# A change to a kernel

A Trainium2 kernel in raw Bass. Each change is traced through the code before it is run; then its result is given, and at the end why.

## The kernel

This version passes the check below. Parts that the changes do not touch are left out, as marked.

~~~python
from contextlib import ExitStack
import numpy as np
import concourse.bass as bass
from concourse import mybir
F32 = mybir.dt.float32
F32R = mybir.dt.float32r
I32 = mybir.dt.int32
ALU = mybir.AluOpType
ACT = mybir.ActivationFunctionType
TABLES = 26
FEATURES = TABLES + 1
SLOTS = 32
COLUMNS = 14
PAIR_PARTS = 4
HOT = (0, 2, 1, 7, 13, 16, 19, 21, 23, 25)
HOT_PARTS = (10, 10, 8, 8, 8, 8, 8, 8, 8, 8)
STEPS = ((0, 8, 2), (0, 0, 8), (1, 8, 2), (1, 0, 8)) + tuple((n, 0, 8) for n in range(2, len(HOT)))
STEP_PARTS = 8
GATHERED = tuple(i for i in range(TABLES) if i not in HOT)
UNIT, BLOCK = 32, 64
TOGETHER = 4
GROUPS = len(GATHERED) // TOGETHER
UNITS_PER_TILE = 4
GATHERS = UNITS_PER_TILE * GROUPS
RING = 4
TURN_EARLY = {5 + u: u for u in range(7)}
EARLY = len(TURN_EARLY)
WARM = (4, 4, 4, 2)
FEATURE_OF = (0, *(1 + i for i in HOT), *(1 + i for i in GATHERED))
# ... lines 30 to 42 left out
FREE_ROWS = ((27, 5, 0, 4), (59, 5, 0, 4), (91, 5, 0, 3), (123, 3, 0, 3), (64, 64, 3, 1))
def dense_places():
    return [(p, i) for row, rows, part, parts in FREE_ROWS for p in range(row, row + rows) for i in range(part, part + parts)]
def pieces():
    whole = [(n * BLOCK, BLOCK) for n in range(7)]
    return whole + [(7 * BLOCK, UNIT), (7 * BLOCK + UNIT, UNIT)]
PIECES = pieces()
def pieces_through(sample):
    return sum(first + count <= sample for first, count in PIECES)
def dlrm_program(nc, ids, gathered_tables, hot_ids, hot_tables, dense_t, w_pairs, w_again, w2, columns, last_rows, late_rows, y):
    dim, batch = dense_t.shape
    P = 128
    tiles, units, blocks = batch // P, batch // UNIT, batch // BLOCK
    tile_blocks, quads = P // BLOCK, BLOCK // 4
    hidden1, hidden2 = w_pairs.shape[2], w2.shape[1]
    n1, n2 = hidden1 // P, hidden2 // P
    n_hot = len(HOT)
    table_ring, ids_ring, unit_ring = 6, 6, 8
    n_steps = len(STEPS)
    hot_list = [(n, c) for n, (of, first, count) in enumerate(STEPS) for c in range(count)]
    act_share = [i for i, (n, c) in enumerate(hot_list) if c == 5]
    assert GROUPS == 4 and len(GATHERED) % TOGETHER == 0 and hidden1 == 512 and 1 + n_hot + len(GATHERED) == FEATURES
    with ExitStack() as ctx:
        def sbuf(name, shape, dt=F32):
            return ctx.enter_context(nc.sbuf_tensor(name, shape, dt))
        def psum(name, shape):
            return ctx.enter_context(nc.psum_tensor(name, shape, F32))
        def sem(name):
            return ctx.enter_context(nc.semaphore(name))
        ids_sb = sbuf("ids_sb", [P, tiles + 1, GATHERS], I32)
        row_at = sbuf("row_at", [P, tiles, GATHERS], I32)
        rows = sbuf("rows", [P, unit_ring, GROUPS, dim])
        whole_t = sbuf("whole_t", [P, 1 + n_hot, batch])
        features_t = sbuf("features_t", [P, RING * BLOCK, SLOTS])
        pairs = sbuf("pairs", [P, 2, 2, PAIR_PARTS, P])
        late_sb = sbuf("late_sb", [P, PAIR_PARTS], I32)
        w_pairs_sb = sbuf("w_pairs_sb", [P, PAIR_PARTS, hidden1])
        w_again_sb = sbuf("w_again_sb", [P, PAIR_PARTS, hidden1])
        w2_sb = sbuf("w2_sb", [P, n1, hidden2])
        b1_sb = sbuf("b1_sb", [P, n1])
        last_rows_sb = sbuf("last_rows_sb", [P, 2, hidden2])
        hidden1_t = sbuf("hidden1_t", [P, n1, P])
        biased2 = sbuf("biased2", [P, 2, hidden2])
        weighed2 = sbuf("weighed2", [P, 2, hidden2])
        y_columns = sbuf("y_columns", [P, tiles])
        y_rows = sbuf("y_rows", [tiles, P])
        ident = sbuf("ident", [P, P])
        row_ids = sbuf("row_ids", [P, 2, max(HOT_PARTS)])
# ... lines 91 to 98 left out
        layer1_ps = psum("layer1_ps", [P, 512])
        layer2_ps = psum("layer2_ps", [P, 512])
        ids_in, dense_in, rows_found = sem("ids_in"), sem("dense_in"), sem("rows_found")
        hot_ids_in = [sem(f"hot_ids_in{n}") for n in range(n_hot)]
        hot_in = [sem(f"hot_in{n}") for n in range(n_steps)]
        weights_in, pair_weights_in = sem("weights_in"), sem("pair_weights_in")
        w_summed, start_zeroed = sem("w_summed"), sem("start_zeroed")
        w_banked = sem("w_banked")
        ident_zeroed, ident_made, row_ids_made = sem("ident_zeroed"), sem("ident_made"), sem("row_ids_made")
        hi_made, hi_banked, lo_made, distance_made = sem("hi_made"), sem("hi_banked"), sem("lo_made"), sem("distance_made")
        one_hot_dve, one_hot_act = sem("one_hot_dve"), sem("one_hot_act")
        step_used, whole_made = sem("step_used"), sem("whole_made")
        dense_joined = [sem(f"dense_joined{t}") for t in range(tiles)]
        rows_in = [sem(f"rows_in{u}") for u in range(units)]
        first_ids_in = sem("first_ids_in")
        last_rows_in = sem("last_rows_in")
        turned, placed = sem("turned"), sem("placed")
        whole_placed, first_placed = sem("whole_placed"), sem("first_placed")
        gram_done, pairs_act, pairs_dve, folded = sem("gram_done"), sem("pairs_act"), sem("pairs_dve"), sem("folded")
        layer1_done, layer1_out = sem("layer1_done"), sem("layer1_out")
        layer2_done, layer2_biased = sem("layer2_done"), sem("layer2_biased")
        y_out, y_turned, y_copied, y_stored = sem("y_out"), sem("y_turned"), sem("y_copied"), sem("y_stored")
        n_pair_loads, n_other_loads = 2, 4
        slots = features_t[:, :, :].rearrange("p b s -> p s b")
        first_gathered = 1 + n_hot
        def ring_at(n):
            return n % RING * BLOCK
        flat_features = features_t[:, :, :].rearrange("p b s -> p (b s)")
        def turned_at(u):
            return turn_ps[:, u % 2, :]
        def unit_columns(u):
            at = ring_at(u // 2) + u % 2 * UNIT
            return features_t[:, at:at + UNIT, first_gathered:FEATURES]
        def turned_unit(u):
            return turned_at(u).rearrange("p (b s) -> p b s", s=TOGETHER * GROUPS)
        last_turned = turned_at(units)[:, 0:UNIT * TOGETHER].rearrange("p (b s) -> p b s", s=TOGETHER)
        def pair_block(n, j, k):
            count = len(range(k, COLUMNS, 4))
            first, size = PIECES[n]
            b, nq = first % P + j, size // 4
            at = 2 * COLUMNS * (j % 2)
            src = gram_ps[32 * j:32 * j + FEATURES, n % 2, 0:nq, at:at + 2 * COLUMNS].rearrange("p q (h c) -> p q h c", h=2)
            src = src[:, :, :, k:k + 4 * (count - 1) + 1:4].rearrange("p q h i -> p h i q")
            return pairs[32 * k:32 * k + FEATURES, first // P % 2, :, 0:count, b:b + 4 * (nq - 1) + 1:4], src
        def quadrants_of_act(n):
            return (0,) if n == 7 else (0, 1)
        def hot_bank(n):
            return gram_ps[:, (n + n_hot) % 2, 0:quads // 2, :].rearrange("p q c -> p (q c)")
        banks = [layer1_ps[:, :], layer2_ps[:, :], gram_ps[:, 0, quads // 2:, :].rearrange("p q c -> p (q c)")]
        weight_banks = [layer1_ps[:, :], layer2_ps[:, :]]
        banked = [(n, c, min(count - c, 4)) for n, (of, first, count) in enumerate(STEPS) for c in range(0, count, 4)]
        def banked_before(n):
            return len([at for at in banked if at[0] < n])
        def columns_of(c, count):
            return slice(c * dim, (c + count) * dim)
        def row_id(n, c):
            of, first, count = STEPS[n]
            return row_ids[:, int(HOT_PARTS[of] != STEP_PARTS), first + c:first + c + 1]
        def last_of_table(n):
            return n + 1 == n_steps or STEPS[n + 1][0] != STEPS[n][0]
        def one_hot_at(i):
            n, c = hot_list[i]
            return one_hot[:, n % 2, c, :]
        def parts_made(n, of_act):
            return len([i for i, (m, c) in enumerate(hot_list) if m < n and (i in act_share) == of_act])
        layer1_at = [layer1_ps[:, m * P:(m + 1) * P] for m in range(n1)]
        layer2_at = [layer2_ps[:, h * hidden2:(h + 1) * hidden2] for h in range(2)]
        spare = gram_ps[:, 1, quads // 2:quads // 2 + 2, :].rearrange("p q c -> p (q c)")
        last_layer1_at = [layer1_ps[:, 0:P], turn_ps[:, 0, 0:P], turn_ps[:, 1, 0:P], spare]
        y_rows_at = layer1_ps[0:tiles, P:2 * P]
        def table_of(n):
            of, first, count = STEPS[n]
            at = (sum(HOT_PARTS[:of]) + first) * dim
            return hot_tables[:, at:at + count * dim]
        with nc.Block() as block:
            @block.sync
            def _(sp):
                sp.dma_start(ids_sb[:, 0:2, :], ids[:, 0:2, :]).then_inc(first_ids_in, 16)
                for n, (of, first, count) in enumerate(STEPS):
                    if n == 2:
                        sp.wait_ge(hot_in[0], 16)
                    if of != STEPS[n - 1][0] or n == 0:
                        if of >= ids_ring:
                            sp.wait_ge(one_hot_dve, parts_made(n - ids_ring + 1, False))
                            sp.wait_ge(one_hot_act, parts_made(n - ids_ring + 1, True))
                        sp.dma_start(hot_ids_sb[:, of % ids_ring, :], hot_ids[of:of + 1, :].broadcast_to([P, batch])).then_inc(hot_ids_in[of], 16)
                    if n >= table_ring:
                        sp.wait_ge(lo_made, banked_before(n - table_ring + 1))
                    if n >= 2:
                        sp.dma_start(table_sb[:, n % table_ring, 0:count * dim], table_of(n)).then_inc(hot_in[n], 16)
                    if n == 3:
                        sp.dma_start(ids_sb[:, 2:, :], ids[:, 2:, :]).then_inc(ids_in, 16)
                sp.dma_start(whole_t[:, 0, :], dense_t).then_inc(dense_in, 16)
                sp.dma_start(w_pairs_sb[:, :, :], w_pairs).then_inc(pair_weights_in, 16)
                sp.dma_start(w_again_sb[:, :, :], w_again).then_inc(pair_weights_in, 16)
                sp.dma_start(w2_sb[:, :, :], w2.rearrange("(c p) n -> p c n", p=P)).then_inc(weights_in, 16)
                sp.dma_start(last_rows_sb[:, :, :], last_rows.broadcast_to([P, 2, hidden2])).then_inc(weights_in, 16)
                def join_dense(t):
                    at = 0
                    for row, rows, part, parts in FREE_ROWS:
                        sp.dma_start(pairs[row:row + rows, t % 2, 0, part:part + parts, :],
                                     dense_t[at:at + rows * parts, t * P:(t + 1) * P].rearrange("(r i) b -> r i b", i=parts)
                                     ).then_inc(dense_joined[t], 16)
                        at += rows * parts
                sp.wait_ge(start_zeroed, 3)
                join_dense(0)
                join_dense(1)
                for t in range(tiles - 2):
                    sp.wait_ge(layer1_done, (t + 1) * n1)
                    join_dense(t + 2)
                sp.wait_ge(y_copied, 1)
                sp.dma_start(y.rearrange("(t p) o -> t (p o)", p=P), y_rows[:, :]).then_inc(y_stored, 16)
                sp.wait_ge(y_stored, 16)
            @block.gpsimd
            def _(pool):
                nc.gpsimd.memset(ident[:, :], 0.0).then_inc(ident_zeroed, 1)
                for kind, parts in enumerate((STEP_PARTS, max(HOT_PARTS))):
                    nc.gpsimd.iota(row_ids[:, kind, 0:parts], pattern=[[1, parts]], base=0, channel_multiplier=parts,
                                   allow_small_or_imprecise_dtypes=True).then_inc(row_ids_made, 1)
                pool.wait_ge(ident_zeroed, 1)
                nc.gpsimd.affine_select(out=ident[:, :], in_=ident[:, :], compare_op=ALU.not_equal, fill=1.0,
                                        base=0, pattern=[[-1, P]], channel_multiplier=1).then_inc(ident_made, 1)
                for t in range(tiles):
                    pool.wait_ge(rows_found, 1 + min(t, 1))
                    for h in range(UNITS_PER_TILE):
                        u = UNITS_PER_TILE * t + h
                        if unit_ring <= u < unit_ring + EARLY:
                            pool.wait_ge(step_used, [n for n, early in TURN_EARLY.items() if early == u - unit_ring][0] + 1)
                        elif u >= unit_ring + EARLY:
                            pool.wait_ge(turned, u - unit_ring - EARLY + 1)
                        for m in range(GROUPS):
                            at = h * GROUPS + m
                            pool.indirect_dma_start(rows[:, u % unit_ring, m, :], None, gathered_tables,
                                                    bass.IndirectOffsetOnAxis(ap=row_at[:, t, at:at + 1], axis=0)
                                                    ).then_inc(last_rows_in if t == tiles - 1 and at == GATHERS - 1
                                                               else rows_in[UNITS_PER_TILE * t + h], 16)
            @block.scalar
            def _(act):
                act.dma_start(table_sb[:, 0, 0:STEPS[0][2] * dim], table_of(0)).then_inc(hot_in[0], 16)
                act.dma_start(table_sb[:, 1, :], table_of(1)).then_inc(hot_in[1], 16)
                act.dma_start(b1_sb[:, :], columns).then_inc(weights_in, 16)
                act.dma_start(late_sb[:, :], late_rows).then_inc(weights_in, 16)
                def place_unit(u):
                    if u // 2 >= RING:
                        act.wait_ge(gram_done, u // 2 - RING + 1)
                    if u >= EARLY:
                        act.wait_ge(turned, u - EARLY + 1)
                    else:
                        act.wait_ge(step_used, [n for n, early in TURN_EARLY.items() if early == u][0] + 1)
                    act.copy(unit_columns(u), turned_unit(u)).then_inc(placed, 1)
                def place_last_unit():
                    u, most = units - 1, TOGETHER * (GROUPS - 1)
                    act.wait_ge(gram_done, u // 2 - RING + 1)
                    act.wait_ge(turned, u - EARLY + 1)
                    act.copy(unit_columns(u)[:, :, 0:most], turned_unit(u)[:, :, 0:most]).then_inc(placed, 1)
                    act.wait_ge(turned, u - EARLY + 2)
                    act.copy(unit_columns(u)[:, :, most:], last_turned).then_inc(placed, 1)
                def act_part(n):
                    at = [hot_list[i][0] for i in act_share].index(n)
                    return at, act_share[at]
                def distance_part(n):
                    of = STEPS[n][0]
                    at, i = act_part(n)
                    act.wait_ge(hot_ids_in[of], 16)
                    if at >= 2:
                        act.wait_ge(one_hot_act, at - 1)
                    nc.scalar.activation(distance[:, at % 2, :], hot_ids_sb[:, of % ids_ring, :], ACT.Abs, scale=-1.0,
                                         bias=row_id(*hot_list[i])).then_inc(distance_made, 1)
                def one_hot_part(n):
                    at, i = act_part(n)
                    if n >= 2:
                        act.wait_ge(step_used, n - 1)
                    act.wait_ge(distance_made, at + 1)
                    nc.scalar.activation(one_hot_at(i), distance[:, at % 2, :], ACT.Relu, scale=-1.0,
                                         bias=1.0).then_inc(one_hot_act, 1)
                def high_part(n):
                    act.wait_ge(hot_in[n], 16)
                    if n >= 3:
                        act.wait_ge(step_used, n - 2)
                    own = columns_of(0, STEPS[n][2])
                    nc.scalar.activation(table_hi[:, n % 3, own], table_sb[:, n % table_ring, own], ACT.Copy).then_inc(hi_made, 1)
                def bank_high(n):
                    for at, (step, c, count) in enumerate(banked):
                        if step == n:
                            if at >= 3:
                                act.wait_ge(lo_made, at - 2)
                            act.wait_ge(hi_made, n + 1)
                            nc.scalar.activation(banks[at % 3][:, 0:count * dim], table_hi[:, n % 3, columns_of(c, count)].bitcast(F32),
                                                 ACT.Copy).then_inc(hi_banked, 1)
                def copy_whole(n):
                    of = STEPS[n][0]
                    act.wait_ge(step_used, n + 1)
                    for first, end in ((0, BLOCK), (BLOCK, RING * BLOCK)) if of == n_hot - 1 else ((0, RING * BLOCK),):
                        act.copy(features_t[:, first:end, 1 + of], hot_bank(of)[:, first:end]).then_inc(first_placed, 1)
                    nc.scalar.activation(whole_t[:, 1 + of, RING * BLOCK:], hot_bank(of)[:, RING * BLOCK:], ACT.Copy).then_inc(whole_made, 1)
                def bank_weights(parts):
                    act.wait_ge(pair_weights_in, 16 * n_pair_loads)
                    for i in parts:
                        if i < 2:
                            act.wait_ge(lo_made, len(banked))
                        else:
                            act.wait_ge(w_summed, i - 1)
                        nc.scalar.activation(weight_banks[i % 2], w_again_sb[:, i, :], ACT.Copy).then_inc(w_banked, 1)
                high_part(0)
                bank_high(0)
                high_part(1)
# ... lines 305 to 312 left out
                for n in range(2, n_steps):
# ... lines 314 to 320 left out
                        distance_part(n + 1)
                    if n + 2 < n_steps:
                        bank_high(n + 2)
                    if n == n_steps - 1:
                        bank_weights((0, 1))
                    if n - 1 in TURN_EARLY:
                        place_unit(TURN_EARLY[n - 1])
                    if n == n_steps - 1:
                        bank_weights((2, 3))
                copy_whole(n_steps - 1)
                place_unit(TURN_EARLY[n_steps - 1])
                place_unit(7)
                def pairs_of_act(n, quadrants=(0, 1)):
                    act.wait_ge(gram_done, n + 1)
                    for j in quadrants:
                        for k in range(4):
                            last = act.copy(*pair_block(n, j, k))
                    if j == quadrants_of_act(n)[-1]:
                        last.then_inc(pairs_act, 1)
                def layer1_relu(t, at):
                    if t >= 1:
                        act.wait_ge(layer2_done, t)
                    for m in range(n1):
                        if t < tiles - 1:
                            act.wait_ge(layer1_done, (t + 1) * n1)
                        else:
                            act.wait_ge(layer1_done, t * n1 + m + 1)
                        nc.scalar.activation(hidden1_t[:, m, :], at[m], ACT.Relu, bias=b1_sb[:, m:m + 1]).then_inc(layer1_out, 1)
# ... lines 349 to 371 left out
                layer1_relu(tiles - 1, last_layer1_at)
                act.wait_ge(y_turned, 1)
                act.copy(y_rows[:, :], y_rows_at).then_inc(y_copied, 1)
            @block.vector
            def _(dve):
                nc.vector.memset(features_t[:, :, FEATURES:SLOTS], 0.0).then_inc(start_zeroed, 1)
                dve.wait_ge(first_ids_in, 16)
                nc.vector.tensor_tensor(row_at[:, 0, :], ids_sb[:, 1, :], ids_sb[:, 0, :], ALU.add).then_inc(rows_found, 1)
                dve.wait_ge(row_ids_made, 2)
                def find_other_rows():
                    dve.wait_ge(ids_in, 16)
                    starts = ids_sb[:, 0:1, :].broadcast_to([P, tiles - 1, GATHERS])
                    nc.vector.tensor_tensor(row_at[:, 1:, :], ids_sb[:, 2:, :], starts, ALU.add).then_inc(rows_found, 1)
                def place_whole(n):
                    dve.wait_ge(gram_done, n - RING + 1)
                    at = ring_at(n)
                    nc.vector.tensor_copy(slots[:, 0:first_gathered, at:at + BLOCK],
                                          whole_t[:, :, n * BLOCK:(n + 1) * BLOCK]).then_inc(whole_placed, 1)
                def low_pieces(n, pieces):
                    for at in [at for at, (step, c, count) in enumerate(banked) if step == n][pieces]:
                        step, c, count = banked[at]
                        own = columns_of(c, count)
                        dve.wait_ge(hi_banked, at + 1)
                        nc.vector.tensor_tensor(table_lo[:, n % 3, own], table_sb[:, n % table_ring, own],
                                                banks[at % 3][:, 0:count * dim], ALU.subtract).then_inc(lo_made, 1)
                first_piece, second_piece = slice(0, 1), slice(1, None)
                for i, (n, c) in enumerate(hot_list):
                    of = STEPS[n][0]
                    if c == 0:
                        dve.wait_ge(hot_ids_in[of], 16)
                        if n >= 2:
                            dve.wait_ge(step_used, n - 1)
# ... lines 404 to 414 left out
                    if n == n_steps - 1 and c in (1, 4):
                        nc.vector.memset(pairs[:, c // 4, :, :, :], 0.0).then_inc(start_zeroed, 1)
                    if n + 1 < n_steps and n > 0:
                        if c == (7 if n == 1 else min(2, STEPS[n][2] - 1)):
                            low_pieces(n + 1, first_piece)
                        if c == (7 if n == 1 else min(6, STEPS[n][2] - 1)):
                            low_pieces(n + 1, second_piece)
                dve.wait_ge(dense_in, 16)
                nc.vector.tensor_copy(slots[:, 0, 0:RING * BLOCK], whole_t[:, 0, 0:RING * BLOCK]).then_inc(whole_placed, RING)
                for n in range(PAIR_PARTS):
                    dve.wait_ge(w_banked, n + 1)
                    nc.vector.tensor_tensor(w_pairs_sb[:, n, :], w_pairs_sb[:, n, :], weight_banks[n % 2], ALU.add).then_inc(w_summed, 1)
                dve.wait_ge(whole_made, n_hot)
                def pairs_of_dve(n):
                    dve.wait_ge(gram_done, n + 1)
                    for j in [j for j in range(4) if j not in quadrants_of_act(n)]:
                        for k in range(4):
                            last = nc.vector.tensor_copy(*pair_block(n, j, k))
                    last.then_inc(pairs_dve, 1)
                def fold(n):
                    dve.wait_ge(pairs_act, n + 1)
                    dve.wait_ge(pairs_dve, n + 1)
                    first, size = PIECES[n]
                    dve.wait_ge(dense_joined[first // P], 16 * len(FREE_ROWS))
                    b = first % P
                    both = pairs[:, first // P % 2, :, :, b:b + size]
                    late = late_sb[:, :].rearrange("p (i o) -> p i o", o=1).broadcast_to([P, PAIR_PARTS, size])
                    nc.vector.copy_predicated(both[:, 0], late, both[:, 1]).then_inc(folded, 1)
                def score(t):
                    dve.wait_ge(layer2_done, t + 1)
                    nc.vector.tensor_tensor(biased2[:, t % 2, :], layer2_at[t % 2], last_rows_sb[:, 0, :], ALU.add).then_inc(layer2_biased, 1)
                    dve.wait_ge(layer2_biased, t + 1)
                    nc.vector.scalar_tensor_tensor(weighed2[:, t % 2, :], biased2[:, t % 2, :], 0.0, last_rows_sb[:, 1, :], ALU.max, ALU.mult,
                                                   accum_out=y_columns[:, t:t + 1]).then_inc(y_out, 1)
                dve.wait_ge(weights_in, 16 * n_other_loads)
                pairs_of_dve(0)
                pairs_of_dve(1)
                fold(0)
                fold(1)
                place_whole(4)
                pairs_of_dve(2)
                fold(2)
                pairs_of_dve(3)
                fold(3)
                place_whole(5)
                score(0)
                pairs_of_dve(4)
                fold(4)
                place_whole(6)
                pairs_of_dve(5)
                fold(5)
                place_whole(7)
                score(1)
                pairs_of_dve(6)
                pairs_of_dve(7)
# ... lines 470 to 476 left out
            def _(pe):
                def turn_unit(u):
                    if u >= 2:
                        pe.wait_ge(placed, u - 1)
                    pe.wait_ge(rows_in[u], 16 * GROUPS)
                    for m in range(GROUPS):
                        out = turned_unit(u)[:, :, m * TOGETHER:(m + 1) * TOGETHER].rearrange("p b s -> p s b")
                        last = nc.tensor.transpose(out, rows[:, u % unit_ring, m, :], ident[:, :])
                    if u >= EARLY:
                        last.then_inc(turned, 1)
                def turn_last_unit():
                    u = units - 1
                    pe.wait_ge(placed, u - 1)
                    pe.wait_ge(rows_in[u], 16 * (GROUPS - 1))
                    for m in range(GROUPS - 1):
                        out = turned_unit(u)[:, :, m * TOGETHER:(m + 1) * TOGETHER].rearrange("p b s -> p s b")
                        last = nc.tensor.transpose(out, rows[:, u % unit_ring, m, :], ident[:, :])
                    last.then_inc(turned, 1)
                    pe.wait_ge(placed, u)
                    pe.wait_ge(last_rows_in, 16)
                    nc.tensor.transpose(last_turned.rearrange("p b s -> p s b"), rows[:, u % unit_ring, GROUPS - 1, :], ident[:, :]).then_inc(turned, 1)
                def products(n):
                    first, size = PIECES[n]
                    of = first // BLOCK
                    pe.wait_ge(whole_placed, of + 1)
                    pe.wait_ge(first_placed, n_hot + min(of, 1))
                    pe.wait_ge(placed, (first + size) // UNIT + (first + size == batch))
                    if n < 2:
                        pe.wait_ge(whole_made, n_hot - 1 + n)
                    else:
                        pe.wait_ge(pairs_act, n - 1)
                        pe.wait_ge(pairs_dve, n - 1)
                    for q in range(size // 4):
                        for h in range(2):
                            b = ring_at(of) + first % BLOCK + q * 4 + 2 * h
                            last = nc.tensor.matmul(gram_ps[64 * h:64 * h + SLOTS + FEATURES, n % 2, q, 0:4 * COLUMNS],
                                                    flat_features[:, b * SLOTS:b * SLOTS + SLOTS + FEATURES],
                                                    features_t[:, b:b + 2, 0:2 * COLUMNS], start=True, stop=True)
                    last.then_inc(gram_done, 1)
                def layer1_pairs(t, m, at):
                    pe.wait_ge(folded, pieces_through((t + 1) * P))
                    for i in range(PAIR_PARTS):
                        last = nc.tensor.matmul(at[m], w_pairs_sb[:, i, m * P:(m + 1) * P], pairs[:, t % 2, 0, i, :],
                                                start=(i == 0), stop=(i == PAIR_PARTS - 1))
                    last.then_inc(layer1_done, 1)
                def layer1(t, parts):
                    if t >= 1:
                        pe.wait_ge(layer1_out, t * n1)
                    for m in parts:
                        layer1_pairs(t, m, layer1_at)
                def layer2(t):
                    if t >= 1:
                        pe.wait_ge(layer2_biased, t)
                    for i in range(n1):
                        if t == tiles - 1:
                            pe.wait_ge(layer1_out, t * n1 + i + 1)
                        elif i == 0:
                            pe.wait_ge(layer1_out, (t + 1) * n1)
                        last = nc.tensor.matmul(layer2_at[t % 2], hidden1_t[:, i, :], w2_sb[:, i, :],
                                                start=(i == 0), stop=(i == n1 - 1))
                    last.then_inc(layer2_done, 1)
                pe.wait_ge(ident_made, 1)
                for copies in WARM:
                    idents = ident[:, :].rearrange("p (o c) -> p o c", o=1).broadcast_to([P, copies, P])
                    nc.tensor.matmul(turn_ps[:, 1, 0:copies * P], ident[:, :], idents, start=True, stop=True)
                for i, (n, c) in enumerate(hot_list):
                    of, first, count = STEPS[n]
                    if c == STEP_PARTS - 2 and n in TURN_EARLY:
                        turn_unit(TURN_EARLY[n])
                    if c == 0 and of >= 2:
                        pe.wait_ge(whole_made, of - 1)
                    if c == 0:
                        pe.wait_ge(hi_made, n + 1)
                    if c % 4 == 0:
                        pe.wait_ge(lo_made, banked.index((n, c, min(count - c, 4))) + 1)
                    if i in act_share:
                        pe.wait_ge(one_hot_act, act_share.index(i) + 1)
                    else:
                        pe.wait_ge(one_hot_dve, i + 1 - len([a for a in act_share if a < i]))
                    own = columns_of(c, 1)
                    begins, ends = n == 0 or of != STEPS[n - 1][0], last_of_table(n)
# ... lines 558 to 560 left out
                                            start=False, stop=(ends and c == count - 1))
                    if c == count - 1:
                        last.then_inc(step_used, 1)
                turn_unit(7)
                products(0)
                products(1)
                turn_unit(8)
                products(2)
                turn_unit(9)
                pe.wait_ge(w_summed, PAIR_PARTS)
                layer1(0, (0, 1, 2, 3))
                products(3)
# ... lines 573 to 590 left out
                layer2(2)
                for m in range(n1):
                    layer1_pairs(tiles - 1, m, last_layer1_at)
                layer2(tiles - 1)
                pe.wait_ge(y_out, tiles)
                nc.tensor.matmul(y_rows_at, y_columns[:, :], ident[:, :], start=True, stop=True).then_inc(y_turned, 1)
def kernel(**inputs):
    import numpy as _np
    import concourse.bacc as _bacc
    from concourse import mybir as _mybir
    from concourse.bass_utils import run_bass_kernel_spmd as _run
    nc = _bacc.Bacc("TRN2", target_bir_lowering=False, num_devices=1)
    arrays = {}
    def give(name, a):
        a = _np.ascontiguousarray(a)
        arrays[f"in_{name}"] = a
        return nc.dram_tensor(f"in_{name}", a.shape, _mybir.dt.from_np(a.dtype), kind="ExternalInput").ap()
    w1 = _np.asarray(inputs["W_top1"])
    dim = inputs["r_dense_features"].shape[1]
    pair_row = {}
    for a in range(FEATURES):
        for b in range(a + 1, FEATURES):
            pair_row[a, b] = dim + len(pair_row)
    w_pairs = _np.zeros((128, PAIR_PARTS, w1.shape[1]), w1.dtype)
    late_rows = _np.zeros((128, PAIR_PARTS), _np.int32)
    for p, i, pair, late in pair_places():
        late_rows[p, i] = late
        if pair is not None:
            w_pairs[p, i] = w1[pair_row[tuple(sorted(FEATURE_OF[s] for s in pair))]]
    w_again = _np.zeros_like(w_pairs)
    for d, (p, i) in enumerate(dense_places()):
        w_pairs[p, i] = w1[d]
        w_again[p, i] = w1[dim + len(pair_row) + d]
    columns = _np.asarray(inputs["b_top1"]).reshape(-1, 128).T
    last_rows = _np.stack([_np.asarray(inputs[n]).reshape(-1) for n in ("b_top2", "W_top3")])[None]
    tables = [_np.asarray(inputs[f"tbl_{i}"]) for i in range(TABLES)]
    ids = _np.asarray(inputs["ids"])
    by_unit = ids[:, list(GATHERED)].reshape(-1, UNITS_PER_TILE, UNIT, GROUPS, TOGETHER)
    by_unit = by_unit.transpose(4, 2, 0, 1, 3).reshape(128, -1, UNITS_PER_TILE * GROUPS)
    starts = _np.cumsum([0] + [tables[i].shape[0] for i in GATHERED])[:-1].astype(_np.int32)
    unit_starts = _np.tile(_np.repeat(starts.reshape(GROUPS, TOGETHER).T, UNIT, axis=0), UNITS_PER_TILE)
    table_starts = unit_starts.astype(_np.int32)
    hot_tables = []
    for i, parts in zip(HOT, HOT_PARTS):
        padded = _np.zeros((128 * parts, dim), w1.dtype)
        padded[:tables[i].shape[0]] = tables[i]
        hot_tables.append(padded.reshape(128, parts * dim))
    args = [
        give("ids", _np.concatenate([table_starts[:, None], by_unit], axis=1)),
        give("gathered_tables", _np.concatenate([tables[i] for i in GATHERED])),
        give("hot_ids", ids.T[list(HOT)]),
        give("hot_tables", _np.concatenate(hot_tables, axis=1)),
        give("dense_t", _np.asarray(inputs["r_dense_features"]).T),
        give("w_pairs", w_pairs),
        give("w_again", w_again),
        give("w2", inputs["W_top2"]),
        give("columns", columns),
        give("last_rows", last_rows),
        give("late_rows", late_rows),
    ]
    y = nc.dram_tensor("y", (inputs["ids"].shape[0], 1), _mybir.dt.float32, kind="ExternalOutput").ap()
    dlrm_program(nc, *args, y)
    r = _run(nc, [arrays], core_ids=[0])
    return r.results[0]["y"]
~~~

## The check

Each version is built for the chip and then run in the instruction-level simulator with its race detector on. The run must end, and the outputs must be finite and agree with the reference within bounds. A version can fail by a data race, a semaphore race, a deadlock, NaN or inf, wrong values, a read of memory that it has not written, or a refusal by the build. The simulator fills memory that was never written with NaN and refuses most reads of bytes that still belong to an earlier tile.

## Change 1, to the kernel above

~~~diff
--- before.py
+++ after.py
@@ -22,8 +22,7 @@
 GROUPS = len(GATHERED) // TOGETHER
 UNITS_PER_TILE = 4
 GATHERS = UNITS_PER_TILE * GROUPS
-RING = 4
-TURN_EARLY = {5 + u: u for u in range(7)}
+TURN_EARLY = {4 + u: u for u in range(8)}
 EARLY = len(TURN_EARLY)
 WARM = (4, 4, 4, 2)
 FEATURE_OF = (0, *(1 + i for i in HOT), *(1 + i for i in GATHERED))
@@ -57,7 +56,7 @@
     hidden1, hidden2 = w_pairs.shape[2], w2.shape[1]
     n1, n2 = hidden1 // P, hidden2 // P
     n_hot = len(HOT)
-    table_ring, ids_ring, unit_ring = 6, 6, 8
+    table_ring, ids_ring, unit_ring = 5, 4, 8
     n_steps = len(STEPS)
     hot_list = [(n, c) for n, (of, first, count) in enumerate(STEPS) for c in range(count)]
     act_share = [i for i, (n, c) in enumerate(hot_list) if c == 5]
@@ -72,8 +71,8 @@
         ids_sb = sbuf("ids_sb", [P, tiles + 1, GATHERS], I32)
         row_at = sbuf("row_at", [P, tiles, GATHERS], I32)
         rows = sbuf("rows", [P, unit_ring, GROUPS, dim])
-        whole_t = sbuf("whole_t", [P, 1 + n_hot, batch])
-        features_t = sbuf("features_t", [P, RING * BLOCK, SLOTS])
+        dense_sb = sbuf("dense_sb", [P, batch])
+        features_t = sbuf("features_t", [P, batch, SLOTS])
         pairs = sbuf("pairs", [P, 2, 2, PAIR_PARTS, P])
         late_sb = sbuf("late_sb", [P, PAIR_PARTS], I32)
         w_pairs_sb = sbuf("w_pairs_sb", [P, PAIR_PARTS, hidden1])
@@ -82,8 +81,9 @@
         b1_sb = sbuf("b1_sb", [P, n1])
         last_rows_sb = sbuf("last_rows_sb", [P, 2, hidden2])
         hidden1_t = sbuf("hidden1_t", [P, n1, P])
-        biased2 = sbuf("biased2", [P, 2, hidden2])
+        biased2 = sbuf("biased2", [P, hidden2])
         weighed2 = sbuf("weighed2", [P, 2, hidden2])
+        ones = sbuf("ones", [1, P])
         y_columns = sbuf("y_columns", [P, tiles])
         y_rows = sbuf("y_rows", [tiles, P])
         ident = sbuf("ident", [P, P])
@@ -103,32 +103,28 @@
         hot_in = [sem(f"hot_in{n}") for n in range(n_steps)]
         weights_in, pair_weights_in = sem("weights_in"), sem("pair_weights_in")
         w_summed, start_zeroed = sem("w_summed"), sem("start_zeroed")
-        w_banked = sem("w_banked")
+        ones_made = sem("ones_made")
         ident_zeroed, ident_made, row_ids_made = sem("ident_zeroed"), sem("ident_made"), sem("row_ids_made")
         hi_made, hi_banked, lo_made, distance_made = sem("hi_made"), sem("hi_banked"), sem("lo_made"), sem("distance_made")
         one_hot_dve, one_hot_act = sem("one_hot_dve"), sem("one_hot_act")
-        step_used, whole_made = sem("step_used"), sem("whole_made")
+        step_used, hot_placed = sem("step_used"), sem("hot_placed")
         dense_joined = [sem(f"dense_joined{t}") for t in range(tiles)]
         rows_in = [sem(f"rows_in{u}") for u in range(units)]
         first_ids_in = sem("first_ids_in")
         last_rows_in = sem("last_rows_in")
         turned, placed = sem("turned"), sem("placed")
-        whole_placed, first_placed = sem("whole_placed"), sem("first_placed")
+        dense_placed = sem("dense_placed")
         gram_done, pairs_act, pairs_dve, folded = sem("gram_done"), sem("pairs_act"), sem("pairs_dve"), sem("folded")
         layer1_done, layer1_out = sem("layer1_done"), sem("layer1_out")
         layer2_done, layer2_biased = sem("layer2_done"), sem("layer2_biased")
         y_out, y_turned, y_copied, y_stored = sem("y_out"), sem("y_turned"), sem("y_copied"), sem("y_stored")
         n_pair_loads, n_other_loads = 2, 4
-        slots = features_t[:, :, :].rearrange("p b s -> p s b")
         first_gathered = 1 + n_hot
-        def ring_at(n):
-            return n % RING * BLOCK
         flat_features = features_t[:, :, :].rearrange("p b s -> p (b s)")
         def turned_at(u):
             return turn_ps[:, u % 2, :]
         def unit_columns(u):
-            at = ring_at(u // 2) + u % 2 * UNIT
-            return features_t[:, at:at + UNIT, first_gathered:FEATURES]
+            return features_t[:, u * UNIT:(u + 1) * UNIT, first_gathered:FEATURES]
         def turned_unit(u):
             return turned_at(u).rearrange("p (b s) -> p b s", s=TOGETHER * GROUPS)
         last_turned = turned_at(units)[:, 0:UNIT * TOGETHER].rearrange("p (b s) -> p b s", s=TOGETHER)
@@ -145,7 +141,6 @@
         def hot_bank(n):
             return gram_ps[:, (n + n_hot) % 2, 0:quads // 2, :].rearrange("p q c -> p (q c)")
         banks = [layer1_ps[:, :], layer2_ps[:, :], gram_ps[:, 0, quads // 2:, :].rearrange("p q c -> p (q c)")]
-        weight_banks = [layer1_ps[:, :], layer2_ps[:, :]]
         banked = [(n, c, min(count - c, 4)) for n, (of, first, count) in enumerate(STEPS) for c in range(0, count, 4)]
         def banked_before(n):
             return len([at for at in banked if at[0] < n])
@@ -156,6 +151,8 @@
             return row_ids[:, int(HOT_PARTS[of] != STEP_PARTS), first + c:first + c + 1]
         def last_of_table(n):
             return n + 1 == n_steps or STEPS[n + 1][0] != STEPS[n][0]
+        def steps_through(table):
+            return len([at for at in STEPS if at[0] <= table])
         def one_hot_at(i):
             n, c = hot_list[i]
             return one_hot[:, n % 2, c, :]
@@ -179,8 +176,8 @@
                         sp.wait_ge(hot_in[0], 16)
                     if of != STEPS[n - 1][0] or n == 0:
                         if of >= ids_ring:
-                            sp.wait_ge(one_hot_dve, parts_made(n - ids_ring + 1, False))
-                            sp.wait_ge(one_hot_act, parts_made(n - ids_ring + 1, True))
+                            sp.wait_ge(one_hot_dve, parts_made(steps_through(of - ids_ring), False))
+                            sp.wait_ge(one_hot_act, parts_made(steps_through(of - ids_ring), True))
                         sp.dma_start(hot_ids_sb[:, of % ids_ring, :], hot_ids[of:of + 1, :].broadcast_to([P, batch])).then_inc(hot_ids_in[of], 16)
                     if n >= table_ring:
                         sp.wait_ge(lo_made, banked_before(n - table_ring + 1))
@@ -188,11 +185,13 @@
                         sp.dma_start(table_sb[:, n % table_ring, 0:count * dim], table_of(n)).then_inc(hot_in[n], 16)
                     if n == 3:
                         sp.dma_start(ids_sb[:, 2:, :], ids[:, 2:, :]).then_inc(ids_in, 16)
-                sp.dma_start(whole_t[:, 0, :], dense_t).then_inc(dense_in, 16)
+                sp.dma_start(dense_sb[:, :], dense_t).then_inc(dense_in, 16)
                 sp.dma_start(w_pairs_sb[:, :, :], w_pairs).then_inc(pair_weights_in, 16)
                 sp.dma_start(w_again_sb[:, :, :], w_again).then_inc(pair_weights_in, 16)
                 sp.dma_start(w2_sb[:, :, :], w2.rearrange("(c p) n -> p c n", p=P)).then_inc(weights_in, 16)
                 sp.dma_start(last_rows_sb[:, :, :], last_rows.broadcast_to([P, 2, hidden2])).then_inc(weights_in, 16)
+                sp.dma_start(b1_sb[:, :], columns).then_inc(weights_in, 16)
+                sp.dma_start(late_sb[:, :], late_rows).then_inc(weights_in, 16)
                 def join_dense(t):
                     at = 0
                     for row, rows, part, parts in FREE_ROWS:
@@ -200,7 +199,7 @@
                                      dense_t[at:at + rows * parts, t * P:(t + 1) * P].rearrange("(r i) b -> r i b", i=parts)
                                      ).then_inc(dense_joined[t], 16)
                         at += rows * parts
-                sp.wait_ge(start_zeroed, 3)
+                sp.wait_ge(start_zeroed, 4)
                 join_dense(0)
                 join_dense(1)
                 for t in range(tiles - 2):
@@ -236,11 +235,7 @@
             def _(act):
                 act.dma_start(table_sb[:, 0, 0:STEPS[0][2] * dim], table_of(0)).then_inc(hot_in[0], 16)
                 act.dma_start(table_sb[:, 1, :], table_of(1)).then_inc(hot_in[1], 16)
-                act.dma_start(b1_sb[:, :], columns).then_inc(weights_in, 16)
-                act.dma_start(late_sb[:, :], late_rows).then_inc(weights_in, 16)
                 def place_unit(u):
-                    if u // 2 >= RING:
-                        act.wait_ge(gram_done, u // 2 - RING + 1)
                     if u >= EARLY:
                         act.wait_ge(turned, u - EARLY + 1)
                     else:
@@ -248,7 +243,6 @@
                     act.copy(unit_columns(u), turned_unit(u)).then_inc(placed, 1)
                 def place_last_unit():
                     u, most = units - 1, TOGETHER * (GROUPS - 1)
-                    act.wait_ge(gram_done, u // 2 - RING + 1)
                     act.wait_ge(turned, u - EARLY + 1)
                     act.copy(unit_columns(u)[:, :, 0:most], turned_unit(u)[:, :, 0:most]).then_inc(placed, 1)
                     act.wait_ge(turned, u - EARLY + 2)
@@ -288,17 +282,8 @@
                 def copy_whole(n):
                     of = STEPS[n][0]
                     act.wait_ge(step_used, n + 1)
-                    for first, end in ((0, BLOCK), (BLOCK, RING * BLOCK)) if of == n_hot - 1 else ((0, RING * BLOCK),):
-                        act.copy(features_t[:, first:end, 1 + of], hot_bank(of)[:, first:end]).then_inc(first_placed, 1)
-                    nc.scalar.activation(whole_t[:, 1 + of, RING * BLOCK:], hot_bank(of)[:, RING * BLOCK:], ACT.Copy).then_inc(whole_made, 1)
-                def bank_weights(parts):
-                    act.wait_ge(pair_weights_in, 16 * n_pair_loads)
-                    for i in parts:
-                        if i < 2:
-                            act.wait_ge(lo_made, len(banked))
-                        else:
-                            act.wait_ge(w_summed, i - 1)
-                        nc.scalar.activation(weight_banks[i % 2], w_again_sb[:, i, :], ACT.Copy).then_inc(w_banked, 1)
+                    for first, end in ((0, BLOCK), (BLOCK, batch)) if of == n_hot - 1 else ((0, batch),):
+                        act.copy(features_t[:, first:end, 1 + of], hot_bank(of)[:, first:end]).then_inc(hot_placed, 1)
                 high_part(0)
                 bank_high(0)
                 high_part(1)
@@ -321,15 +306,10 @@
                         distance_part(n + 1)
                     if n + 2 < n_steps:
                         bank_high(n + 2)
-                    if n == n_steps - 1:
-                        bank_weights((0, 1))
                     if n - 1 in TURN_EARLY:
                         place_unit(TURN_EARLY[n - 1])
-                    if n == n_steps - 1:
-                        bank_weights((2, 3))
                 copy_whole(n_steps - 1)
                 place_unit(TURN_EARLY[n_steps - 1])
-                place_unit(7)
                 def pairs_of_act(n, quadrants=(0, 1)):
                     act.wait_ge(gram_done, n + 1)
                     for j in quadrants:
@@ -374,19 +354,15 @@
                 act.copy(y_rows[:, :], y_rows_at).then_inc(y_copied, 1)
             @block.vector
             def _(dve):
-                nc.vector.memset(features_t[:, :, FEATURES:SLOTS], 0.0).then_inc(start_zeroed, 1)
+                nc.vector.memset(features_t[:, 0:batch // 2, FEATURES:SLOTS], 0.0).then_inc(start_zeroed, 1)
                 dve.wait_ge(first_ids_in, 16)
                 nc.vector.tensor_tensor(row_at[:, 0, :], ids_sb[:, 1, :], ids_sb[:, 0, :], ALU.add).then_inc(rows_found, 1)
+                nc.vector.memset(features_t[:, batch // 2:, FEATURES:SLOTS], 0.0).then_inc(start_zeroed, 1)
                 dve.wait_ge(row_ids_made, 2)
                 def find_other_rows():
                     dve.wait_ge(ids_in, 16)
                     starts = ids_sb[:, 0:1, :].broadcast_to([P, tiles - 1, GATHERS])
                     nc.vector.tensor_tensor(row_at[:, 1:, :], ids_sb[:, 2:, :], starts, ALU.add).then_inc(rows_found, 1)
-                def place_whole(n):
-                    dve.wait_ge(gram_done, n - RING + 1)
-                    at = ring_at(n)
-                    nc.vector.tensor_copy(slots[:, 0:first_gathered, at:at + BLOCK],
-                                          whole_t[:, :, n * BLOCK:(n + 1) * BLOCK]).then_inc(whole_placed, 1)
                 def low_pieces(n, pieces):
                     for at in [at for at, (step, c, count) in enumerate(banked) if step == n][pieces]:
                         step, c, count = banked[at]
@@ -420,11 +396,10 @@
                         if c == (7 if n == 1 else min(6, STEPS[n][2] - 1)):
                             low_pieces(n + 1, second_piece)
                 dve.wait_ge(dense_in, 16)
-                nc.vector.tensor_copy(slots[:, 0, 0:RING * BLOCK], whole_t[:, 0, 0:RING * BLOCK]).then_inc(whole_placed, RING)
+                nc.vector.tensor_copy(features_t[:, :, 0], dense_sb[:, :]).then_inc(dense_placed, 1)
+                dve.wait_ge(pair_weights_in, 16 * n_pair_loads)
                 for n in range(PAIR_PARTS):
-                    dve.wait_ge(w_banked, n + 1)
-                    nc.vector.tensor_tensor(w_pairs_sb[:, n, :], w_pairs_sb[:, n, :], weight_banks[n % 2], ALU.add).then_inc(w_summed, 1)
-                dve.wait_ge(whole_made, n_hot)
+                    nc.vector.tensor_tensor(w_pairs_sb[:, n, :], w_pairs_sb[:, n, :], w_again_sb[:, n, :], ALU.add).then_inc(w_summed, 1)
                 def pairs_of_dve(n):
                     dve.wait_ge(gram_done, n + 1)
                     for j in [j for j in range(4) if j not in quadrants_of_act(n)]:
@@ -442,28 +417,28 @@
                     nc.vector.copy_predicated(both[:, 0], late, both[:, 1]).then_inc(folded, 1)
                 def score(t):
                     dve.wait_ge(layer2_done, t + 1)
-                    nc.vector.tensor_tensor(biased2[:, t % 2, :], layer2_at[t % 2], last_rows_sb[:, 0, :], ALU.add).then_inc(layer2_biased, 1)
-                    dve.wait_ge(layer2_biased, t + 1)
-                    nc.vector.scalar_tensor_tensor(weighed2[:, t % 2, :], biased2[:, t % 2, :], 0.0, last_rows_sb[:, 1, :], ALU.max, ALU.mult,
+                    biased = layer2_at[t % 2]
+                    if t < tiles - 1:
+                        nc.vector.tensor_tensor(biased2[:, :], layer2_at[t % 2], last_rows_sb[:, 0, :], ALU.add).then_inc(layer2_biased, 1)
+                        dve.wait_ge(layer2_biased, t + 1)
+                        biased = biased2[:, :]
+                    nc.vector.scalar_tensor_tensor(weighed2[:, t % 2, :], biased, 0.0, last_rows_sb[:, 1, :], ALU.max, ALU.mult,
                                                    accum_out=y_columns[:, t:t + 1]).then_inc(y_out, 1)
+                nc.vector.memset(ones[:, :], 1.0).then_inc(ones_made, 1)
                 dve.wait_ge(weights_in, 16 * n_other_loads)
                 pairs_of_dve(0)
                 pairs_of_dve(1)
                 fold(0)
                 fold(1)
-                place_whole(4)
                 pairs_of_dve(2)
                 fold(2)
                 pairs_of_dve(3)
                 fold(3)
-                place_whole(5)
                 score(0)
                 pairs_of_dve(4)
                 fold(4)
-                place_whole(6)
                 pairs_of_dve(5)
                 fold(5)
-                place_whole(7)
                 score(1)
                 pairs_of_dve(6)
                 pairs_of_dve(7)
@@ -497,18 +472,16 @@
                     nc.tensor.transpose(last_turned.rearrange("p b s -> p s b"), rows[:, u % unit_ring, GROUPS - 1, :], ident[:, :]).then_inc(turned, 1)
                 def products(n):
                     first, size = PIECES[n]
-                    of = first // BLOCK
-                    pe.wait_ge(whole_placed, of + 1)
-                    pe.wait_ge(first_placed, n_hot + min(of, 1))
+                    if n < 2:
+                        pe.wait_ge(dense_placed, 1)
+                        pe.wait_ge(hot_placed, n_hot + n)
                     pe.wait_ge(placed, (first + size) // UNIT + (first + size == batch))
-                    if n < 2:
-                        pe.wait_ge(whole_made, n_hot - 1 + n)
-                    else:
+                    if n >= 2:
                         pe.wait_ge(pairs_act, n - 1)
                         pe.wait_ge(pairs_dve, n - 1)
                     for q in range(size // 4):
                         for h in range(2):
-                            b = ring_at(of) + first % BLOCK + q * 4 + 2 * h
+                            b = first + q * 4 + 2 * h
                             last = nc.tensor.matmul(gram_ps[64 * h:64 * h + SLOTS + FEATURES, n % 2, q, 0:4 * COLUMNS],
                                                     flat_features[:, b * SLOTS:b * SLOTS + SLOTS + FEATURES],
                                                     features_t[:, b:b + 2, 0:2 * COLUMNS], start=True, stop=True)
@@ -533,8 +506,13 @@
                         elif i == 0:
                             pe.wait_ge(layer1_out, (t + 1) * n1)
                         last = nc.tensor.matmul(layer2_at[t % 2], hidden1_t[:, i, :], w2_sb[:, i, :],
-                                                start=(i == 0), stop=(i == n1 - 1))
+                                                start=(i == 0 and t < tiles - 1), stop=(i == n1 - 1))
                     last.then_inc(layer2_done, 1)
+                def last_bias():
+                    pe.wait_ge(layer2_biased, tiles - 1)
+                    pe.wait_ge(weights_in, 16 * n_other_loads)
+                    pe.wait_ge(ones_made, 1)
+                    nc.tensor.matmul(layer2_at[(tiles - 1) % 2], ones[:, :], last_rows_sb[0:1, 0, :], start=True, stop=False)
                 pe.wait_ge(ident_made, 1)
                 for copies in WARM:
                     idents = ident[:, :].rearrange("p (o c) -> p o c", o=1).broadcast_to([P, copies, P])
@@ -544,7 +522,7 @@
                     if c == STEP_PARTS - 2 and n in TURN_EARLY:
                         turn_unit(TURN_EARLY[n])
                     if c == 0 and of >= 2:
-                        pe.wait_ge(whole_made, of - 1)
+                        pe.wait_ge(hot_placed, of - 1)
                     if c == 0:
                         pe.wait_ge(hi_made, n + 1)
                     if c % 4 == 0:
@@ -561,7 +539,6 @@
                                             start=False, stop=(ends and c == count - 1))
                     if c == count - 1:
                         last.then_inc(step_used, 1)
-                turn_unit(7)
                 products(0)
                 products(1)
                 turn_unit(8)
@@ -591,9 +568,10 @@
                 layer2(2)
                 for m in range(n1):
                     layer1_pairs(tiles - 1, m, last_layer1_at)
+                last_bias()
                 layer2(tiles - 1)
                 pe.wait_ge(y_out, tiles)
-                nc.tensor.matmul(y_rows_at, y_columns[:, :], ident[:, :], start=True, stop=True).then_inc(y_turned, 1)
+                nc.tensor.transpose(y_rows_at, y_columns[:, :], ident[:, :]).then_inc(y_turned, 1)
 def kernel(**inputs):
     import numpy as _np
     import concourse.bacc as _bacc
~~~

### Trace

1. Hunks in order.
- `RING` goes; `TURN_EARLY` maps steps 4..11 to units 0..7, so `EARLY` is 8.
- `table_ring` 6 to 5, `ids_ring` 6 to 4.
- `whole_t` becomes `dense_sb`; `features_t` holds the whole batch; `biased2` has one slot; `ones` is new.
- Semaphores: `w_banked`, `whole_made`, `whole_placed`, `first_placed` go; `ones_made`, `hot_placed`, `dense_placed` arrive.
- `slots`, `ring_at`, `weight_banks` go; `steps_through` arrives; ids-ring waits change.
- sync: `dense_sb`, `b1_sb`, `late_sb` loads; `start_zeroed` 4.
- scalar: `gram_done` waits leave unit placing; `copy_whole` writes `features_t`; `bank_weights` and `place_unit(7)` go.
- vector: split memset, `place_whole` gone, weight sum from SBUF, last `score` reads PSUM, `ones` memset.
- tensor: `products` waits, `last_bias`, `layer2` start flag, `turn_unit(7)` moved, final transpose.

2. Constants. `PIECES` covers 512 samples, so batch 512, tiles 4, units 16, quads 16. `STEPS` has 12 entries. dim is 128, hidden1 512; hidden2 is at most 256, because two `layer2_at` halves share 512 words.

3. SBUF space. Printed buffers in bytes per partition: ids_sb 320, row_at 256, rows 16384, features_t 65536, dense_sb 2048, pairs 8192, late_sb 16, w_pairs and w_again 16384, w2 4096, b1 16, last_rows 2048, hidden1_t 2048, biased2 1024, weighed2 2048, ones 512, y_columns 16, y_rows 512, ident 512, row_ids 80. Sum 122048. Lines 91 to 98 are left out; uses give table_sb 5×4096 = 20480 and hot_ids_sb 4×2048 = 8192. If table_hi and table_lo are three 4096-byte slots each (24576), distance 4096, and one_hot 2×8×2048 = 32768, the total is 212160. The Trainium skill's SBUF page gives about 208 KiB usable, 212992. It fits by about 800 bytes, and a few alignment bytes do not exceed that. The net change is +32768 −20480 −4096 −4096 −1024 +512 = +3584. The margin is thin and partly rests on unprinted shapes, but no printed line overflows it.

4. Early turns. Does every turn meet a free slot of `turn_ps`? Step 4 at c = 6 runs `turn_unit(0)`, step 5 unit 1, step 6 unit 2 with `pe.wait_ge(placed, u - 1)` = 1. Scalar places unit 0 in iteration n = 5, after `step_used` 5, which steps 0 to 4 reach. Before that point iteration 5 has `bank_high(7)`: entries 12 and 13, waiting `lo_made` 10 and 11, the latter being step 6's first piece, made by vector in step 5 at c = 2. Vector's step 5 needs `step_used` 4, and that piece needs `hi_banked` 11, which scalar raises in iteration 4. No cycle. Last trip: unit 7 at step 11 waits `placed` 6, and unit 5 is placed in iteration 10 after `step_used` 10. After the loop `place_unit(TURN_EARLY[n_steps - 1])` places unit 7 after `step_used` 12, so the deleted `place_unit(7)` and `turn_unit(7)` are replaced exactly once each.

5. Later units. `turned` counts units from 8: unit 8 gives 1, and `place_unit(8)` waits 8−8+1 = 1. Unit 15 waits 8 and then 9, and `turn_last_unit` makes both increments. `turn_unit(8)` waits `placed` 7, covering unit 6, the previous user of slot 0.

6. Gather ring. Units 8..15 fall in `unit_ring <= u < unit_ring + EARLY`; unit 8 waits `step_used` 5, after step 4's turn; unit 15 waits 12. Transposes precede the incrementing matmul on the tensor queue, and the Trainium skill's TensorE page says matmuls complete in program order. Does unit 4, now at step 8, get its ids in time? `find_other_rows` is called in left-out lines. `ids_in` is loaded at sync n = 3 with no ring wait before it. Vector can be in step 9 while step 8 runs, so only a call later than that would stall; none is visible.

7. Smaller rings. sync n = 5 waits `lo_made` ≥ 1, which freed slot 0: low follows `hi_banked`, which follows `hi_made`, so both readers are past. n = 11 waits `banked_before(7)` = 12, step 6 included. Can the wait block a needed load? `high_part(n)` itself waits for steps through n−3, whose low parts are already made, so no. Ids: table 4 at n = 6 waits `parts_made(steps_through(0))`, steps 0 and 1, both parts of table 0; table 5 waits four steps; table 6 five. The scalar one-hot follows its distance read, so `one_hot_act` covers that reader.

8. Hot columns. `hot_placed` gets 1 per table for 0..8 and 2 for table 9: 11. Table `of` waits `of - 1`, exactly tables 0..of−2, the last including the same-parity bank. `products(0)` waits 10: table 9's first 64 samples are written, and its largest b is 62, reading samples 62 and 63 only. It writes `gram_ps[:, 0]`; table 8's bank has been copied by 9, and `banks[2]` was finished by the last step's `lo_made` 22 (entries 6 + 16). `products(1)` waits 11, so table 9's bank in half 1 is fully read. Later products inherit these waits in queue order.

9. Features without a ring. Samples are each written once, so no `gram_done` wait is needed for reuse. Zero slots 27..31: both memsets precede the `dense_placed` copy on vector, as does the `pairs` clearing. Slot 0 is filled for all 512 samples by `features_t[:, :, 0]`. `products` waits `dense_placed`, which closes coverage and ordering.

10. Removed waits. `bank_weights` carried `lo_made` 22 and `pair_weights_in`. The second moved to vector as `16 * n_pair_loads`. For the first, tensor itself waits 22 before step 11's second half, ahead of `layer1(0, ...)`. Vector's dropped `whole_made` protected only `place_whole`. `start_zeroed` now receives two feature memsets and two pairs memsets, 4. `weights_in` still receives four loads; scalar's `b1_sb` read is ordered through `layer1_done`, `folded` and vector's 64 wait.

11. `biased2` with one slot: score(1)'s write follows score(0)'s read on the in-order vector queue. The drain described for VectorE empties the pipe before the next instruction starts, and the new read after it waits `layer2_biased`. This WAR closes there.

12. Last tile. `last_bias` multiplies ones [1,128] by `last_rows_sb[0:1, 0, :]`, giving [128,256] with `start=True`; all four `layer2(3)` matmuls then have start False. Its clear covers the bank, including tile 2's half: `layer2_biased` 3 means score(2) already read it. Score 3 omits its increment, and visible waits need at most 3. Its read has one PSUM input and one SBUF input, legal by the PSUM page, and waits `layer2_done` 4. `ones_made` and `weights_in` guard operands. No cycle: score(2) needs only layer2(2).

13. Output. `transpose(y_rows_at, y_columns, ident)` takes [128,4] to [4,128], fp32 in and out, equal to the former product. `layer1_ps` was read before the last `layer2`, and `y_out` 4 orders `y_columns`.

14. Weighing. No certain fault emerges from the printed lines. The remaining risks are the thin SBUF margin and unseen loop lines. The riskiest new access is the last bias group in the shared layer2 bank, closed by `pe.wait_ge(layer2_biased, tiles - 1)`. The forecast is a pass.

Verdict before the run: it passes the check (chance of passing: 86 in 100).

### Result

The version passed the check. It also gave the right result on a Trainium2 chip.

## Why change 1 passed

A near version failed with a data race:

~~~text
PsumBankConflict: PSUM bank conflict (core 0): PE WRITE(layer2_ps) and the earlier DVE READ(layer2_ps) both use PSUM bank 7, partitions 0-31, and nothing orders them: the earlier instruction is DVE instruction #198 and engine PE is only synchronized with DVE instructions through #197.
Prior Instruction I-960 : DVE TensorTensor wait:S[layer2_done]>=3 out=[dt.float32@biased2_set:[[256, 128], [1, 256]]] in=[dt.float32@layer2_ps_set:[[512, 128], [1, 256]], dt.float32@last_rows_sb_set:[[512, 128], [1, 256]]] op=AluOpType.add  update:S[layer2_biased]++1
[cut]
~~~

From that version to this one:

~~~diff
--- before.py
+++ after.py
@@ -83,5 +83,5 @@
         hidden1_t = sbuf("hidden1_t", [P, n1, P])
         biased2 = sbuf("biased2", [P, hidden2])
-        weighed2 = sbuf("weighed2", [P, hidden2])
+        weighed2 = sbuf("weighed2", [P, 2, hidden2])
         ones = sbuf("ones", [1, P])
         y_columns = sbuf("y_columns", [P, tiles])
@@ -423,5 +423,5 @@
                         dve.wait_ge(layer2_biased, t + 1)
                         biased = biased2[:, :]
-                    nc.vector.scalar_tensor_tensor(weighed2[:, :], biased, 0.0, last_rows_sb[:, 1, :], ALU.max, ALU.mult,
+                    nc.vector.scalar_tensor_tensor(weighed2[:, t % 2, :], biased, 0.0, last_rows_sb[:, 1, :], ALU.max, ALU.mult,
                                                    accum_out=y_columns[:, t:t + 1]).then_inc(y_out, 1)
                 nc.vector.memset(ones[:, :], 1.0).then_inc(ones_made, 1)
@@ -510,5 +510,5 @@
                     last.then_inc(layer2_done, 1)
                 def last_bias():
-                    pe.wait_ge(layer2_biased, tiles - 2)
+                    pe.wait_ge(layer2_biased, tiles - 1)
                     pe.wait_ge(weights_in, 16 * n_other_loads)
                     pe.wait_ge(ones_made, 1)
~~~

The place most easily broken is the last tile's bias product. `last_bias` writes `layer2_at[(tiles - 1) % 2]`, the second half of `layer2_ps`, with `start=True`, before `layer2(3)` is ready. Tile 2's half lies in the same bank, and vector still reads it in `score(2)`. Disjoint columns do not help: the PSUM page of the Trainium skill says two engines on one bank and quadrant collide.

`pe.wait_ge(layer2_biased, tiles - 1)` waits for 3. `score` raises `layer2_biased` once for each of tiles 0, 1 and 2, on the `tensor_tensor` that reads the bank, so 3 means the third read is finished.

The near version waited for `tiles - 2`, which is 2. Its message names a PE write of `layer2_ps` against the earlier DVE read #198, a TensorTensor waiting `layer2_done` >= 3, which is `score(2)`, and says PE was synchronized only through #197. The wait that `layer2(3)` itself holds for 3 comes after `last_bias`, too late.

That `start=True` clears only written-bits, and tile 2's sums are complete, so it does them no harm; the four later products have start False and accumulate on the bias. The rule comes from the message and the skill page; the count comes from the code.

The trace in hindsight. Step 12 decided it: it named the bank shared with tile 2's half and counted 3. Step 14 quoted the wait and ranked that access as the riskiest.

Step 11 is false where it says the drain "empties the pipe before the next instruction starts" and takes this as closing the hazard. The VectorE page says the drain is not a data-visibility fence and that an instruction not held starts earlier. The closing order is in the code: between the two, `fold(4)` makes vector wait for `pairs_dve` 5, which the last copy of `pairs_of_dve(4)` raises, and that copy stands after `score(0)`'s read in the same in-order queue.

Step 3 guessed the shapes of `table_hi`, `table_lo`, `one_hot` and `distance`; the pass settles that the space suffices. Step 6 left the `find_other_rows` call open; the pass settles that too.

To carry over. When a bias is moved into an early `start=True` matmul, check that its wait covers every other engine's read anywhere in that PSUM bank, and count the increments up to the last such read.
